# A change to a kernel

A Trainium2 kernel in raw Bass. Each change is traced through the code before it is run; then its result is given, and at the end why.

## The inputs

From the reference program:

~~~python
kernel_name = 'mk_macaron_d1_jaxref_r8_efb70e'
_drawn_inputs = setup_inputs
def setup_inputs(seed: int=0):
    np.random.seed(seed)
    _w = jnp.asarray
    def _L0_attn_setup():
        import jax, jax.numpy as jnp
        import numpy as np
        B, S, D_IN, D_OUT = (4, 256, 128, 128)
        key = jax.random.key(seed)
        k1, k2, k3, k4 = jax.random.split(key, 4)
        scale = 1.0 / np.sqrt(D_IN)
        return {'x': jax.random.normal(k1, (B, S, D_IN), dtype=jnp.float32), 'W_q': jax.random.normal(k2, (D_IN, D_OUT), dtype=jnp.float32) * scale, 'W_k': jax.random.normal(k3, (D_IN, D_OUT), dtype=jnp.float32) * scale, 'W_v': jax.random.normal(k4, (D_IN, D_OUT), dtype=jnp.float32) * scale}
    _L0_attn_in = _L0_attn_setup()
    def _L0_ffn_setup():
        import jax, jax.numpy as jnp
        import numpy as np
        BLOCK = 16
        _GRID = jnp.array([0.0, 0.5, 1.0, 1.5, 2.0, 3.0, 4.0, 6.0], dtype=jnp.float32)
        _MID = jnp.array([0.25, 0.75, 1.25, 1.75, 2.5, 3.5, 5.0], dtype=jnp.float32)
        def fp4_quant_dequant(x):
            shape = x.shape
            xb = x.reshape(shape[:-1] + (shape[-1] // BLOCK, BLOCK))
            scale = jnp.max(jnp.abs(xb), axis=-1, keepdims=True) / 6.0
            scale = jnp.maximum(scale, jnp.float32(1e-12))
            xn = xb / scale
            idx = jnp.searchsorted(_MID, jnp.abs(xn))
            q = _GRID[idx] * jnp.sign(xn) * scale
            return q.reshape(shape)
        def fp4_linear(x, w):
            xq = fp4_quant_dequant(x)
            wq = fp4_quant_dequant(w)
            return jnp.einsum('bsk,nk->bsn', xq, wq)
        key = jax.random.key(seed)
        k1, k2, k3, k4 = jax.random.split(key, 4)
        H, I = (128, 352)
        x = jax.random.normal(k1, (4, 512, H), dtype=jnp.float32)
        w_gate = jax.random.normal(k2, (I, H), dtype=jnp.float32) * 0.02
        w_up = jax.random.normal(k3, (I, H), dtype=jnp.float32) * 0.02
        w_down = jax.random.normal(k4, (H, I), dtype=jnp.float32) * 0.02
        return {'x': x, 'w_gate': w_gate, 'w_up': w_up, 'w_down': w_down}
    _L0_ffn_in = _L0_ffn_setup()
    _d = {'L0_attn_x': _L0_attn_in['x'], 'L0_attn_W_q': _L0_attn_in['W_q'], 'L0_attn_W_k': _L0_attn_in['W_k'], 'L0_attn_W_v': _L0_attn_in['W_v'], 'L0_ffn_w_gate': _L0_ffn_in['w_gate'], 'L0_ffn_w_up': _L0_ffn_in['w_up'], 'L0_ffn_w_down': _L0_ffn_in['w_down']}
    _x0 = _d['L0_attn_x']
    _d['L0_attn_x'] = jax.random.normal(jax.random.fold_in(jax.random.key(seed), 1), (8, 512, 128), dtype=_x0.dtype)
    del _x0
    return _d
def setup_inputs(seed=0):
    import zlib
    import numpy as np
    out = dict(_drawn_inputs(seed))
    spreads = {}
    factors = {'L0_ffn_w_gate': 5.753, 'L0_ffn_w_up': 5.591, 'L0_ffn_w_down': 5.614}
    for name, (base, spread) in spreads.items():
        noise = np.random.default_rng([zlib.crc32(name.encode()), seed]).standard_normal(out[name].shape)
        drawn = base * np.exp(spread * noise) if base else spread * noise
        out[name] = jnp.asarray(drawn.astype(out[name].dtype))
    for name, factor in factors.items():
        out[name] = (out[name] * factor).astype(out[name].dtype)
    return out
~~~

## The kernel

This version passes the check below.

~~~python
from contextlib import ExitStack
import concourse.bass as bass
from concourse import mybir
F32 = mybir.dt.float32
BF16 = mybir.dt.bfloat16
ALU = mybir.AluOpType
ACT = mybir.ActivationFunctionType
AX = mybir.AxisListType
P = 128
BLOCK = 16
EPS = 1e-5
LEAST_SCALE = 1e-12
ROUND_SQUARE = 0.19 * 2.0 ** 22
ROUND_BASE = 1.125 * 2.0 ** 22
TIE_DOWN = 1.0 + 2.0 ** -21
def macaron_kernel(nc, x, W_q, W_k, W_v, w_gate, w_up, w_down, out):
    B, SEQ, D = x.shape
    F = w_gate.shape[0]
    T = SEQ // P
    NB = D // BLOCK
    FB = F // BLOCK
    FC = -(-F // P)
    FLAST = F - (FC - 1) * P
    WR = 88
    WC = F // WR
    PAIRS = 2
    assert D == P and T == 4 and WR * WC == F
    x_v = x.rearrange("b (t p) d -> p (b t) d", p=P)
    out_v = out.rearrange("b (t p) d -> p (b t) d", p=P)
    with ExitStack() as ctx:
        def sb(name, shape, dt=F32):
            return ctx.enter_context(nc.sbuf_tensor(name, shape, dt))
        def bank(name):
            return ctx.enter_context(nc.psum_tensor(name, [P, 512], F32))
        def sem(name):
            return ctx.enter_context(nc.semaphore(name))
        resid = sb("resid", [P, B * T, D])
        ident = sb("ident", [P, P])
        ident_b = sb("ident_b", [P, P], BF16)
        causal = sb("causal", [P, P], BF16)
        minus_half = sb("minus_half", [P, T])
        round_base = sb("round_base", [P, 1])
        w_raw = [sb("w_gate_raw", [P, WC * D]), sb("w_up_raw", [P, WC * D]), sb("w_down_raw", [P, F])]
        w_amax = sb("w_amax", [P, 3, WC * NB])
        w_nscale = sb("w_nscale", [P, 3, WC * NB])
        w_down_scale = sb("w_down_scale", [P, 3, WC * NB])
        w_inv = sb("w_inv", [P, 3, WC * NB])
        w_v = sb("w_v", [P, 3, 512])
        w_sq = sb("w_sq", [P, 3, 512], BF16)
        w_sum = sb("w_sum", [P, 3, 512])
        w_q4 = sb("w_q4", [P, 3, 512])
        wguT = sb("wguT", [P, 2, F])
        wdT = sb("wdT", [P, FC, D])
        qkv_raw = sb("qkv_raw", [P, 3, P])
        qkT = sb("qkT", [P, 2, P])
        w_qk = sb("w_qk", [P, P])
        w_v_sb = qkv_raw[:, 2, :]
        xn = sb("xn", [P, T, D])
        x_amax = sb("x_amax", [P, T * NB])
        x_nscale = sb("x_nscale", [P, T * NB])
        x_down_scale = sb("x_down_scale", [P, T * NB])
        x_inv = sb("x_inv", [P, T * NB])
        x_v4 = sb("x_v4", [P, T * D])
        x_sq = sb("x_sq", [P, T * D], BF16)
        x_sum = sb("x_sum", [P, T * D])
        x_ngrid = sb("x_ngrid", [P, T * D])
        xq = sb("xq", [P, 2, T, D])
        x_magic = sb("x_magic", [P, T * D])
        xqT = sb("xqT", [P, 2, T * P])
        sg = sb("sg", [P, 2, 2, F])
        hid = sb("hid", [P, 2, 2, F])
        h_amax = sb("h_amax", [P, 2, 2 * FB])
        h_down_scale = sb("h_down_scale", [P, 2, 2 * FB])
        h_nscale = sb("h_nscale", [P, 2, 2 * FB])
        h_inv = sb("h_inv", [P, 2, 2 * FB])
        h_v4 = sb("h_v4", [P, 2, 2 * F])
        h_sq = sb("h_sq", [P, 2, 2 * F], BF16)
        h_sum = sb("h_sum", [P, 2, 2 * F])
        h_ngrid = sb("h_ngrid", [P, 2, 2 * F])
        hq = sb("hq", [P, 2, 2, FC * P])
        hqT = sb("hqT", [P, 2, FC * P])
        mixed = sb("mixed", [P, T, P])
        an = sb("an", [P, T, D])
        anT = sb("anT", [P, 2, T * P])
        aqT = sb("aqT", [P, 2, T * P])
        av = sb("av", [P, 2, T, D])
        nmax = sb("nmax", [P, T])
        probs = sb("probs", [P, 2, T * P])
        rowsum = sb("rowsum", [P, 2, T])
        rinv = sb("rinv", [P, 2, T])
        probsT = sb("probsT", [P, 2, T * P])
        b_x = bank("b_x")
        b_g = ctx.enter_context(nc.psum_tensor("b_g", [P, 2, 512], F32))
        b_u = ctx.enter_context(nc.psum_tensor("b_u", [P, 2, 512], F32))
        b_t = ctx.enter_context(nc.psum_tensor("b_t", [P, 2, 512], F32))
        b_d = bank("b_d")
        s_x0 = sem("x0_loaded")
        s_x1 = sem("x1_loaded")
        s_x2 = sem("x_rest_loaded")
        s_w = [sem("w_gate_loaded"), sem("w_up_loaded"), sem("w_down_loaded")]
        s_wqkv = sem("wqkv_loaded")
        s_const = sem("constants_made")
        s_wzero = sem("w_raw_zeroed")
        s_wmath = sem("w_math")
        s_wround = sem("w_round_math")
        s_wv = sem("w_v_ready")
        s_wsq = sem("w_sq_ready")
        s_wq4 = sem("w_q4_ready")
        s_wT = sem("w_transposed")
        s_wcopy = sem("w_copied")
        s_qkT = sem("qk_transposed")
        s_qkTc = sem("qk_copied")
        s_qk = sem("w_qk_done")
        s_qkc = sem("w_qk_copied")
        s_xb = sem("x_scale_math")
        s_xscale = sem("x_scale_ready")
        s_xinv = sem("x_inv_ready")
        s_xv = sem("x_v4_ready")
        s_xsq = sem("x_sq_ready")
        s_xmagic = sem("x_magic_ready")
        s_xsum = sem("x_sum_done")
        s_xgrid = sem("x_grid_ready")
        s_xq = sem("xq_ready")
        s_xT = sem("x_transposed")
        s_xqT = sem("xqT_ready")
        s_gate = sem("gate_done")
        s_up = sem("up_done")
        s_silu = sem("silu_done")
        s_h = sem("hidden_done")
        s_hmath = sem("h_scale_math")
        s_hinv = sem("h_inv_ready")
        s_hns = sem("h_nscale_ready")
        s_hv = sem("h_v4_ready")
        s_hsq = sem("h_sq_ready")
        s_hsum = sem("h_sum_done")
        s_hgrid = sem("h_grid_ready")
        s_hq = sem("hq_ready")
        s_hT = sem("h_transposed")
        s_hqT = sem("hqT_ready")
        s_down = sem("down_done")
        s_ffn = sem("ffn_done")
        s_an = sem("an_ready")
        s_anT = sem("an_transposed")
        s_anTc = sem("anT_ready")
        s_aq = sem("q_done")
        s_aqT = sem("aqT_ready")
        s_avp = sem("v_done")
        s_av = sem("av_ready")
        s_sc = sem("scores_done")
        s_nmax = sem("nmax_ready")
        s_exp = sem("probs_ready")
        s_pT = sem("probs_transposed")
        s_pTc = sem("probsT_ready")
        s_o = sem("mixed_done")
        s_rinv = sem("rinv_ready")
        s_mixed = sem("mixed_scaled")
        s_att = sem("attention_done")
        s_out = sem("stored")
        class LayerNorm:
            def __init__(self, name, rows):
                self.rows = rows
                self.stats = sb(f"{name}_stats", [P, T, 6])
                self.mean_var = sb(f"{name}_mean_var", [P, T, 2])
                self.nmean = sb(f"{name}_nmean", [P, T])
                self.var_eps = sb(f"{name}_var_eps", [P, T])
                self.rstd = sb(f"{name}_rstd", [P, T])
                self.nmean_rstd = sb(f"{name}_nmean_rstd", [P, T])
                self.s_stats = sem(f"{name}_stats_done")
                self.s_mean_var = sem(f"{name}_mean_var_done")
                self.s_var = sem(f"{name}_var_ready")
                self.s_rstd = sem(f"{name}_rstd_math")
                self.s_rows = sem(f"{name}_rows_ready")
        ffn_norm = LayerNorm("ffn_norm", xn)
        att_norm = LayerNorm("att_norm", an)
        block = ctx.enter_context(nc.Block())
        def tiles(b, n=T):
            return resid[:, bass.ds(b * T, n), :]
        NONE = -10
        def steps(step, first, last):
            for k in range(first, last + 1):
                step(k, k)
        def loop(eng, step, first, last, unroll):
            with eng.Fori(first, last + 2 - unroll, unroll) as i:
                for u in range(unroll):
                    step(i + u, first + u)
        def run_layers(eng, first, attend, last, weights):
            for k in (-2, -1, 0):
                first(k, k)
                weights(k)
            steps(first, 1, 1)
            loop(eng, first, 2, B - 3, 2)
            attend(-2, -2, (0, 1, 2))
            steps(first, B - 2, B - 2)
            attend(-2, -2, (3,))
            attend(-1, -1, (0,))
            first(B - 1, B - 1, 0, (0, 1))
            attend(-1, -1, (1,))
            first(B - 1, B - 1, 0, (2,))
            attend(-1, -1, (2,))
            first(B, B, 0, (0, 1))
            attend(-1, -1, (3,))
            first(B, B, 0, (2,))
            attend(0, 0, (0,))
            first(B + 1, B + 1, 0, (0,))
            attend(0, 0, (1,))
            first(B + 1, B + 1, 0, (1, 2))
            attend(0, 0, (2, 3))
            steps(attend, 1, 1)
            loop(eng, attend, 2, B - 3, 2)
            last(-3, -3, 1, (0,))
            attend(B - 2, B - 2, (0,))
            last(-3, -3, 1, (1,))
            attend(B - 2, B - 2, (1,))
            last(-3, -3, 1, (2,))
            attend(B - 2, B - 2, (2, 3))
            last(-2, -2, 1, (0,))
            attend(B - 1, B - 1, (0,))
            last(-2, -2, 1, (1,))
            attend(B - 1, B - 1, (1,))
            last(-2, -2, 1, (2,))
            attend(B - 1, B - 1, (2,))
            last(-1, -1, 1, (0,))
            attend(B - 1, B - 1, (3,))
            last(-1, -1, 1, (1,))
            attend(B, B, (0, 1, 2))
            last(-1, -1, 1, (2,))
            attend(B, B, (3,))
            last(0, 0, 1)
            last(1, 1, None)
            loop(eng, last, 2, B - 3, 2)
            steps(last, B - 2, B + 1)
        def seq(k):
            return 0 <= k < B
        def pair(k):
            return 0 <= k < PAIRS * B
        @block.sync
        def _(sp):
            sp.dma_start(resid[:, 0:T, :], x_v[:, 0:T, :]).then_inc(s_x0, 16)
            sp.wait_ge(s_wzero, 2)
            sp.dma_start(w_raw[0][0:WR, :].rearrange("p (c k) -> p c k", c=WC),
                         w_gate.rearrange("(c p) k -> p c k", p=WR)).then_inc(s_w[0], 16)
            sp.dma_start(w_raw[1][0:WR, :].rearrange("p (c k) -> p c k", c=WC),
                         w_up.rearrange("(c p) k -> p c k", p=WR)).then_inc(s_w[1], 16)
            sp.dma_start(resid[:, T:2 * T, :], x_v[:, T:2 * T, :]).then_inc(s_x1, 16)
            sp.dma_start(w_raw[2][:, :], w_down).then_inc(s_w[2], 16)
            sp.dma_start(resid[:, 2 * T:, :], x_v[:, 2 * T:, :]).then_inc(s_x2, 16)
            for n, w in enumerate((W_q, W_k, W_v)):
                sp.dma_start(qkv_raw[:, n, :], w).then_inc(s_wqkv, 16)
            with sp.Fori(0, B) as b:
                sp.wait_ge(s_ffn, b + B + 1)
                sp.dma_start(out_v[:, bass.ds(b * T, T), :], tiles(b)).then_inc(s_out, 16)
            sp.wait_ge(s_out, 16 * B)
        @block.gpsimd
        def _(pool):
            g = nc.gpsimd
            g.memset(w_raw[0][:, :], 0.0).then_inc(s_wzero, 1)
            g.memset(w_raw[1][:, :], 0.0).then_inc(s_wzero, 1)
            g.memset(minus_half[:, :], -0.5).then_inc(s_const, 1)
            g.memset(round_base[:, :], ROUND_BASE).then_inc(s_const, 1)
            g.memset(ident[:, :], 0.0).then_inc(s_const, 1)
            g.memset(ident_b[:, :], 0.0).then_inc(s_const, 1)
            g.memset(causal[:, :], 0.0).then_inc(s_const, 1)
            g.memset(hq[:, :, :, F:], 0.0).then_inc(s_const, 1)
            pool.wait_ge(s_const, 6)
            for m in (ident, ident_b):
                g.affine_select(out=m[:, :], in_=m[:, :], compare_op=ALU.not_equal, fill=1.0, base=0,
                                pattern=[[-1, P]], channel_multiplier=1).then_inc(s_const, 1)
            g.affine_select(out=causal[:, :], in_=causal[:, :], compare_op=ALU.is_ge, fill=-3.0e38, base=0,
                            pattern=[[-1, P]], channel_multiplier=1).then_inc(s_const, 1)
            def inv_std(norm, n, start):
                pool.wait_ge(norm.s_var, n + 1)
                if not start:
                    pool.wait_ge(norm.s_rows, n)
                g.tensor_tensor(norm.rstd[:, :], norm.var_eps[:, :], minus_half[:, :],
                                ALU.pow).then_inc(norm.s_rstd, 1)
                pool.wait_ge(norm.s_rstd, 2 * n + 1)
                g.tensor_tensor(norm.nmean_rstd[:, :], norm.nmean[:, :], norm.rstd[:, :],
                                ALU.mult).then_inc(norm.s_rstd, 1)
            def x_quotient(n):
                pool.wait_ge(s_xinv, n + 1)
                g.tensor_tensor(x_v4[:, :].rearrange("p (n k) -> p n k", k=BLOCK),
                                xn[:, :, :].rearrange("p t (n k) -> p (t n) k", k=BLOCK),
                                x_inv[:, :].unsqueeze(2).to_broadcast([P, T * NB, BLOCK]),
                                ALU.mult).then_inc(s_xv, 1)
            def x_add_magic(n):
                pool.wait_ge(s_xmagic, n + 1)
                pool.wait_ge(s_xgrid, n)
                g.tensor_tensor(x_sum[:, :], x_magic[:, :], x_v4[:, :], ALU.add).then_inc(s_xsum, 1)
            def x_rescale(n, par, start):
                pool.wait_ge(s_xgrid, n + 1)
                pool.wait_ge(s_xscale, n + 1)
                if not start:
                    pool.wait_ge(s_xT, n - 1)
                g.tensor_tensor(xq[:, par, :, :].rearrange("p t (n k) -> p (t n) k", k=BLOCK),
                                x_ngrid[:, :].rearrange("p (n k) -> p n k", k=BLOCK),
                                x_nscale[:, :].unsqueeze(2).to_broadcast([P, T * NB, BLOCK]),
                                ALU.mult).then_inc(s_xq, 1)
            def h_quotient(n, j):
                pool.wait_ge(s_hinv, n + 1)
                g.tensor_tensor(h_v4[:, j, :].rearrange("p (n k) -> p n k", k=BLOCK),
                                hid[:, j, :, :].rearrange("p t (n k) -> p (t n) k", k=BLOCK),
                                h_inv[:, j, :].unsqueeze(2).to_broadcast([P, 2 * FB, BLOCK]),
                                ALU.mult).then_inc(s_hv, 1)
            def h_rescale(n, j, start):
                pool.wait_ge(s_hgrid, n + 1)
                pool.wait_ge(s_hns, n + 1)
                if not start:
                    pool.wait_ge(s_hT, 2 * n - 2)
                for t in range(2):
                    last = g.tensor_tensor(hq[:, j, t, 0:F].rearrange("p (n k) -> p n k", k=BLOCK),
                                           h_ngrid[:, j, t * F:(t + 1) * F].rearrange("p (n k) -> p n k", k=BLOCK),
                                           h_nscale[:, j, t * FB:(t + 1) * FB].unsqueeze(2)
                                           .to_broadcast([P, FB, BLOCK]), ALU.mult)
                last.then_inc(s_hq, 1)
            def ffn(base):
                def step(b, k, lead=0, parts=(0, 1, 2)):
                    n = base + b
                    xn_, xk = n + (lead or 0), k + lead if lead is not None else NONE
                    if 0 in parts:
                        if pair(2 * k - 3):
                            h_rescale(2 * n - 3, 1, base == 0 and k == 2)
                        if seq(xk + 1):
                            x_quotient(xn_ + 1)
                        if pair(2 * k - 1):
                            h_quotient(2 * n - 1, 1)
                    if 1 in parts:
                        if seq(xk + 1):
                            x_add_magic(xn_ + 1)
                        if seq(xk + 2):
                            inv_std(ffn_norm, xn_ + 2, base == 0 and xk == -2)
                    if 2 in parts:
                        if pair(2 * k - 2):
                            h_rescale(2 * n - 2, 0, base == 0 and k == 1)
                        if seq(xk + 1):
                            x_rescale(xn_ + 1, (xk + 1) % 2, base == 0 and xk < 1)
                        if pair(2 * k):
                            h_quotient(2 * n, 0)
                return step
            def att_step(b, k, parts=range(T)):
                if seq(k + 2) and 1 in parts:
                    inv_std(att_norm, b + 2, k == -2)
                if seq(k - 1) and 3 in parts:
                    pool.wait_ge(s_mixed, b)
                    g.tensor_tensor(tiles(b - 1), tiles(b - 1), mixed[:, :, :], ALU.add).then_inc(s_att, 1)
            run_layers(pool, ffn(0), att_step, ffn(B), lambda k: None)
        @block.scalar
        def _(act):
            s = nc.scalar
            def w_square(m):
                act.wait_ge(s_wv, m + 1)
                n = F if m == 2 else WC * D
                s.activation(w_sq[:, m, 0:n], w_v[:, m, 0:n], ACT.Square, scale=ROUND_SQUARE ** 0.5).then_inc(s_wsq, 1)
            def w_copy(m):
                act.wait_ge(s_wT, m + 1)
                if m < 2:
                    s.activation(wguT[:, m, :], b_g[:, m, 0:F], ACT.Copy).then_inc(s_wcopy, 1)
                else:
                    s.activation(wdT[:, 0:FC - 1, :], b_t[:, 0, 0:(FC - 1) * P].rearrange("p (c n) -> p c n", n=P),
                                 ACT.Copy, scale=0.5).then_inc(s_wcopy, 1)
                    s.activation(wdT[0:FLAST, FC - 1, :], b_t[0:FLAST, 0, (FC - 1) * P:FC * P],
                                 ACT.Copy, scale=0.5).then_inc(s_wcopy, 1)
            def normalise(norm, n, b):
                act.wait_ge(norm.s_rstd, 2 * n + 2)
                for t in range(T):
                    last = s.activation(norm.rows[:, t, :], resid[:, bass.ds(b * T + t, 1), :], ACT.Identity,
                                        bias=norm.nmean_rstd[:, t:t + 1], scale=norm.rstd[:, t:t + 1])
                last.then_inc(norm.s_rows, 1)
            def x_scales(n):
                act.wait_ge(s_xb, 2 * n + 2)
                act.wait_ge(s_xq, n)
                s.activation(x_nscale[:, :], x_down_scale[:, :], ACT.Copy, scale=-1.0 / TIE_DOWN).then_inc(s_xscale, 1)
            def h_scales(n, j, start):
                act.wait_ge(s_hmath, 2 * n + 2)
                if not start:
                    act.wait_ge(s_hq, n - 1)
                s.activation(h_nscale[:, j, :], h_down_scale[:, j, :], ACT.Copy, scale=-1.0 / TIE_DOWN).then_inc(s_hns, 1)
            def x_square(n):
                act.wait_ge(s_xv, n + 1)
                s.activation(x_sq[:, :], x_v4[:, :], ACT.Square, scale=ROUND_SQUARE ** 0.5).then_inc(s_xsq, 1)
            def x_round_number(n):
                act.wait_ge(s_xsq, n + 1)
                act.wait_ge(s_xgrid, n)
                s.activation(x_magic[:, :], x_sq[:, :], ACT.Identity, bias=round_base[:, :]).then_inc(s_xmagic, 1)
            def x_copy(n, par, start):
                act.wait_ge(s_xT, n + 1)
                if not start:
                    act.wait_ge(s_up, 2 * n - 2)
                s.activation(xqT[:, par, :], b_x[:, :], ACT.Copy).then_inc(s_xqT, 1)
            def silu(n, j, start):
                act.wait_ge(s_gate, n + 1)
                if not start:
                    act.wait_ge(s_h, n - 1)
                s.activation(sg[:, j, :, :], b_g[:, :, 0:F], ACT.Silu).then_inc(s_silu, 1)
            def h_square(n, j):
                act.wait_ge(s_hv, n + 1)
                s.activation(h_sq[:, j, :], h_v4[:, j, :], ACT.Square, scale=ROUND_SQUARE ** 0.5).then_inc(s_hsq, 1)
            def h_copy(n, start):
                for t in range(2):
                    act.wait_ge(s_hT, 2 * n + t + 1)
                    if not start:
                        act.wait_ge(s_down, 2 * n - 1 + t)
                    s.activation(hqT[:, t, :], b_t[:, t, 0:FC * P], ACT.Copy).then_inc(s_hqT, 1)
            def ffn_finish(n, b):
                act.wait_ge(s_down, 4 * n + 4)
                s.activation(tiles(b), b_d[:, :].rearrange("p (t d) -> p t d", t=T), ACT.Copy).then_inc(s_ffn, 1)
            def ffn(base):
                def step(b, k, lead=0, parts=(0, 1, 2)):
                    g = base + b
                    gx, xk = g + (lead or 0), k + lead if lead is not None else NONE
                    start = base == 0
                    if 0 in parts:
                        if pair(2 * k - 1):
                            h_scales(2 * g - 1, 1, start and k == 1)
                        if seq(xk + 1):
                            x_scales(gx + 1)
                        if seq(k):
                            silu(2 * g, 0, start and k == 0)
                    if 1 in parts:
                        if seq(xk + 1):
                            x_square(gx + 1)
                            x_round_number(gx + 1)
                        if pair(2 * k - 3):
                            h_copy(2 * g - 3, False)
                        if pair(2 * k - 1):
                            h_square(2 * g - 1, 1)
                        if seq(k):
                            silu(2 * g + 1, 1, start and k == 0)
                    if 2 in parts:
                        if seq(xk + 2):
                            if xk >= -1:
                                act.wait_ge(s_xv, gx + 2)
                            normalise(ffn_norm, gx + 2, b + lead + 2)
                        if pair(2 * k - 3):
                            ffn_finish(g - 2, b - 2)
                        if seq(k):
                            h_scales(2 * g, 0, start and k == 0)
                        if pair(2 * k - 2):
                            h_copy(2 * g - 2, start and k == 1)
                        if seq(k + 1):
                            x_copy(g + 1, (k + 1) % 2, start and k < 1)
                        if seq(k):
                            h_square(2 * g, 0)
                return step
            def weights(k):
                if k == -2:
                    w_square(0)
                elif k == -1:
                    w_square(1)
                    w_copy(0)
                    w_copy(1)
                else:
                    w_square(2)
                    w_copy(2)
                    act.wait_ge(s_qkT, 1)
                    s.activation(qkT[:, :, :], b_d[:, 0:2 * P].rearrange("p (m n) -> p m n", n=P),
                                 ACT.Copy).then_inc(s_qkTc, 1)
                    act.wait_ge(s_qk, 1)
                    s.activation(w_qk[:, :], b_d[:, 0:P], ACT.Copy, scale=float(D) ** -0.5).then_inc(s_qkc, 1)
            def att_step(b, k, parts=range(T)):
                for i in parts:
                    n = 4 * b + i
                    if seq(k):
                        act.wait_ge(s_nmax, n + 1)
                        if k > 0 or i >= 2:
                            act.wait_ge(s_pT, n - 1)
                        if i == 0 and k >= 2:
                            act.wait_ge(s_rinv, b - 1)
                        w = (i + 1) * P
                        s.activation(probs[:, i % 2, 0:w], b_g[:, i % 2, 0:w], ACT.Exp, bias=nmax[:, i:i + 1],
                                     accum_out=rowsum[:, k % 2, i:i + 1]).then_inc(s_exp, 1)
                    if seq(k + 1):
                        nxt = (k + 1) % 2
                        if i == 0:
                            act.wait_ge(s_anT, b + 2)
                            if k >= 1:
                                act.wait_ge(s_sc, 4 * b)
                                act.wait_ge(s_avp, b)
                            s.activation(anT[:, nxt, :], b_x[:, :], ACT.Copy).then_inc(s_anTc, 1)
                        if i == 1:
                            act.wait_ge(s_aq, b + 2)
                            s.activation(aqT[:, nxt, :], b_x[:, :], ACT.Copy).then_inc(s_aqT, 1)
                        if i == 3:
                            act.wait_ge(s_avp, b + 2)
                            if k >= 1:
                                act.wait_ge(s_o, 4 * b)
                            s.activation(av[:, nxt, :, :], b_x[:, :].rearrange("p (t d) -> p t d", t=T),
                                         ACT.Copy).then_inc(s_av, 1)
                    if i == 2 and seq(k - 1):
                        par = (k - 1) % 2
                        act.wait_ge(s_o, 4 * b)
                        act.wait_ge(s_rinv, b)
                        act.wait_ge(s_att, b - 1)
                        for t in range(T):
                            last = s.activation(mixed[:, t, :], b_t[:, par, t * P:(t + 1) * P], ACT.Copy,
                                                scale=rinv[:, par, t:t + 1])
                        last.then_inc(s_mixed, 1)
            run_layers(act, ffn(0), att_step, ffn(B), weights)
        @block.vector
        def _(dve):
            v = nc.vector
            def blocks(ap):
                return ap.rearrange("p (n k) -> p n k", k=BLOCK)
            def spread(ap, n):
                return ap.unsqueeze(2).to_broadcast([P, n, BLOCK])
            def w_quantise(m):
                n = F if m == 2 else WC * D
                c = n // BLOCK
                dve.wait_ge(s_w[m], 16)
                v.tensor_reduce(w_amax[:, m, 0:c], blocks(w_raw[m][:, 0:n]), AX.X, ALU.max,
                                apply_absolute_value=True).then_inc(s_wmath, 1)
                dve.wait_ge(s_wmath, 3 * m + 1)
                v.tensor_scalar(w_down_scale[:, m, 0:c], w_amax[:, m, 0:c], TIE_DOWN / 6.0, LEAST_SCALE,
                                ALU.mult, ALU.max)
                v.tensor_scalar(w_nscale[:, m, 0:c], w_amax[:, m, 0:c], 1.0 / 6.0, LEAST_SCALE,
                                ALU.mult, ALU.max).then_inc(s_wmath, 1)
                dve.wait_ge(s_wmath, 3 * m + 2)
                v.reciprocal(w_inv[:, m, 0:c], w_down_scale[:, m, 0:c]).then_inc(s_wmath, 1)
                dve.wait_ge(s_wmath, 3 * m + 3)
                v.tensor_tensor(blocks(w_v[:, m, 0:n]), blocks(w_raw[m][:, 0:n]), spread(w_inv[:, m, 0:c], c),
                                ALU.mult).then_inc(s_wv, 1)
            def w_round(m):
                n = F if m == 2 else WC * D
                c = n // BLOCK
                dve.wait_ge(s_wsq, m + 1)
                v.scalar_tensor_tensor(w_sum[:, m, 0:n], w_sq[:, m, 0:n], ROUND_BASE, w_v[:, m, 0:n],
                                       ALU.add, ALU.add).then_inc(s_wround, 1)
                dve.wait_ge(s_wround, 2 * m + 1)
                v.scalar_tensor_tensor(w_v[:, m, 0:n], w_sq[:, m, 0:n], ROUND_BASE, w_sum[:, m, 0:n],
                                       ALU.add, ALU.subtract).then_inc(s_wround, 1)
                dve.wait_ge(s_wround, 2 * m + 2)
                v.scalar_tensor_tensor(blocks(w_q4[:, m, 0:n]), blocks(w_v[:, m, 0:n]), -1.0,
                                       spread(w_nscale[:, m, 0:c], c), ALU.mult, ALU.mult).then_inc(s_wq4, 1)
            def moments(norm, b):
                for t in range(T):
                    last = v.bn_stats(norm.stats[:, t, :], resid[:, bass.ds(b * T + t, 1), :])
                last.then_inc(norm.s_stats, 1)
            def mean_variance(norm):
                for t in range(T):
                    last = v.bn_aggr(norm.mean_var[:, t, :], norm.stats[:, t, :])
                last.then_inc(norm.s_mean_var, 1)
            def var_plus_eps(norm, n, start):
                dve.wait_ge(norm.s_mean_var, n + 1)
                if not start:
                    dve.wait_ge(norm.s_rstd, 2 * n)
                v.tensor_scalar(norm.nmean[:, :], norm.mean_var[:, :, 0], -1.0, None, ALU.mult)
                v.tensor_scalar(norm.var_eps[:, :], norm.mean_var[:, :, 1], EPS, None, ALU.add).then_inc(norm.s_var, 1)
            def x_largest(n):
                dve.wait_ge(ffn_norm.s_rows, n + 1)
                v.tensor_reduce(x_amax[:, :], xn[:, :, :].rearrange("p t (n k) -> p (t n) k", k=BLOCK), AX.X,
                                ALU.max, apply_absolute_value=True).then_inc(s_xb, 1)
            def x_down(n):
                dve.wait_ge(s_xb, 2 * n + 1)
                dve.wait_ge(s_xscale, n)
                v.tensor_scalar(x_down_scale[:, :], x_amax[:, :], TIE_DOWN / 6.0, LEAST_SCALE,
                                ALU.mult, ALU.max).then_inc(s_xb, 1)
            def x_inverse(n):
                dve.wait_ge(s_xb, 2 * n + 2)
                dve.wait_ge(s_xv, n)
                v.reciprocal(x_inv[:, :], x_down_scale[:, :]).then_inc(s_xinv, 1)
            def hidden(n, j):
                dve.wait_ge(s_silu, n + 1)
                dve.wait_ge(s_up, n + 1)
                v.tensor_tensor(hid[:, j, :, :], sg[:, j, :, :], b_u[:, :, 0:F], ALU.mult).then_inc(s_h, 1)
            def h_largest(n, j):
                dve.wait_ge(s_h, n + 1)
                v.tensor_reduce(h_amax[:, j, :], hid[:, j, :, :].rearrange("p t (n k) -> p (t n) k", k=BLOCK), AX.X,
                                ALU.max, apply_absolute_value=True).then_inc(s_hmath, 1)
            def h_down(n, j, start):
                dve.wait_ge(s_hmath, 2 * n + 1)
                if not start:
                    dve.wait_ge(s_hns, n - 1)
                v.tensor_scalar(h_down_scale[:, j, :], h_amax[:, j, :], TIE_DOWN / 6.0, LEAST_SCALE,
                                ALU.mult, ALU.max).then_inc(s_hmath, 1)
            def h_inverse(n, j, start):
                dve.wait_ge(s_hmath, 2 * n + 2)
                if not start:
                    dve.wait_ge(s_hv, n - 1)
                v.reciprocal(h_inv[:, j, :], h_down_scale[:, j, :]).then_inc(s_hinv, 1)
            def x_take_magic(n):
                dve.wait_ge(s_xsum, n + 1)
                dve.wait_ge(s_xq, n)
                v.tensor_tensor(x_ngrid[:, :], x_magic[:, :], x_sum[:, :], ALU.subtract).then_inc(s_xgrid, 1)
            def h_add_magic(n, j):
                dve.wait_ge(s_hsq, n + 1)
                v.scalar_tensor_tensor(h_sum[:, j, :], h_sq[:, j, :], ROUND_BASE, h_v4[:, j, :],
                                       ALU.add, ALU.add).then_inc(s_hsum, 1)
            def h_take_magic(n, j, start):
                dve.wait_ge(s_hsum, n + 1)
                if not start:
                    dve.wait_ge(s_hq, n - 1)
                v.scalar_tensor_tensor(h_ngrid[:, j, :], h_sq[:, j, :], ROUND_BASE, h_sum[:, j, :],
                                       ALU.add, ALU.subtract).then_inc(s_hgrid, 1)
            def ffn(base):
                def step(b, k, lead=0, parts=(0, 1, 2)):
                    g = base + b
                    gx, xk = g + (lead or 0), k + lead if lead is not None else NONE
                    x1, x2 = seq(xk + 1), seq(xk + 2)
                    start = base == 0 and k == 1
                    h1, r0, h0 = pair(2 * k - 1), pair(2 * k - 2), pair(2 * k)
                    if 0 in parts:
                        if h1:
                            hidden(2 * g - 1, 1)
                        if x1:
                            x_largest(gx + 1)
                        if h1:
                            h_largest(2 * g - 1, 1)
                        if x1:
                            x_down(gx + 1)
                        if h1:
                            h_down(2 * g - 1, 1, start)
                        if x1:
                            x_inverse(gx + 1)
                        if h1:
                            h_inverse(2 * g - 1, 1, start)
                    if 1 in parts:
                        if r0:
                            h_add_magic(2 * g - 2, 0)
                        if x2:
                            if base == 0:
                                if k == -2:
                                    dve.wait_ge(s_x0, 16)
                                elif k == -1:
                                    dve.wait_ge(s_x1, 16)
                                elif k == 0:
                                    dve.wait_ge(s_x2, 16)
                            else:
                                dve.wait_ge(s_att, b + lead + 3)
                            moments(ffn_norm, b + lead + 2)
                            dve.wait_ge(ffn_norm.s_stats, gx + 3)
                        if r0:
                            h_take_magic(2 * g - 2, 0, start)
                        if x2:
                            mean_variance(ffn_norm)
                    if 2 in parts:
                        if h0:
                            hidden(2 * g, 0)
                        if x2:
                            var_plus_eps(ffn_norm, gx + 2, base == 0 and xk == -2)
                        if h0:
                            h_largest(2 * g, 0)
                        if base == 0 and k == -1:
                            w_quantise(1)
                        if h0:
                            h_down(2 * g, 0, base == 0 and k == 0)
                        if x1:
                            x_take_magic(gx + 1)
                        if h0:
                            h_inverse(2 * g, 0, base == 0 and k == 0)
                        if h1:
                            h_add_magic(2 * g - 1, 1)
                            h_take_magic(2 * g - 1, 1, start)
                return step
            def weights(k):
                if k == -2:
                    w_quantise(0)
                elif k == -1:
                    w_round(0)
                    w_round(1)
                else:
                    w_quantise(2)
                    w_round(2)
            def normalise(norm, n, b):
                dve.wait_ge(norm.s_rstd, 2 * n + 2)
                for t in range(T):
                    last = v.tensor_scalar(norm.rows[:, t, :], resid[:, bass.ds(b * T + t, 1), :].rearrange("p o d -> p (o d)"),
                                           norm.rstd[:, t:t + 1], norm.nmean_rstd[:, t:t + 1], ALU.mult, ALU.add)
                last.then_inc(norm.s_rows, 1)
            def probs_copy(n, i, start):
                dve.wait_ge(s_pT, n + 1)
                if not start:
                    dve.wait_ge(s_o, n - 1)
                w = (i + 1) * P
                v.tensor_copy(probsT[:, i % 2, 0:w], b_u[:, i % 2, 0:w]).then_inc(s_pTc, 1)
            def att_step(b, k, parts=range(T)):
                for i in parts:
                    n = 4 * b + i
                    if seq(k):
                        dve.wait_ge(s_sc, n + 1)
                        if k > 0:
                            dve.wait_ge(s_exp, n - 3)
                        if i == 1 and seq(k + 2):
                            dve.wait_ge(att_norm.s_stats, b + 3)
                        v.tensor_reduce(nmax[:, i:i + 1], b_g[:, i % 2, 0:(i + 1) * P], AX.X, ALU.max,
                                        negate=True).then_inc(s_nmax, 1)
                    elif i == 1 and seq(k + 2):
                        dve.wait_ge(att_norm.s_stats, b + 3)
                    if i == 0 and seq(k - 1):
                        probs_copy(n - 1, 3, False)
                    elif i > 0 and seq(k):
                        probs_copy(n - 1, i - 1, k == 0 and i <= 2)
                    if i == 0 and seq(k + 2):
                        dve.wait_ge(s_ffn, b + 3)
                        moments(att_norm, b + 2)
                    if i == 1 and seq(k + 2):
                        mean_variance(att_norm)
                        var_plus_eps(att_norm, b + 2, k == -2)
                    if i == 3 and seq(k + 2):
                        if k >= -1:
                            dve.wait_ge(s_anT, b + 2)
                        normalise(att_norm, b + 2, b + 2)
                    if i == 1 and seq(k - 1):
                        par = (k - 1) % 2
                        dve.wait_ge(s_exp, 4 * b)
                        if k >= 3:
                            dve.wait_ge(s_mixed, b - 2)
                        v.reciprocal(rinv[:, par, :], rowsum[:, par, :]).then_inc(s_rinv, 1)
            run_layers(dve, ffn(0), att_step, ffn(B), weights)
        @block.tensor
        def _(pe):
            t_ = nc.tensor
            pe.wait_ge(s_const, 9)
            def w_transpose(m):
                pe.wait_ge(s_wq4, m + 1)
                if m < 2:
                    for c in range(WC):
                        last = t_.transpose(b_g[:, m, c * WR:(c + 1) * WR], w_q4[0:WR, m, c * D:(c + 1) * D],
                                            ident[0:WR, 0:WR])
                else:
                    for c in range(FC):
                        r = P if c < FC - 1 else FLAST
                        last = t_.transpose(b_t[0:r, 0, c * P:(c + 1) * P], w_q4[:, m, c * P:c * P + r], ident[:, :])
                last.then_inc(s_wT, 1)
            def weights(k):
                if k == -1:
                    w_transpose(0)
                    w_transpose(1)
                    pe.wait_ge(s_wcopy, 2)
                elif k == 0:
                    w_transpose(2)
                    pe.wait_ge(s_wqkv, 48)
                    for m in range(2):
                        last = t_.transpose(b_d[:, m * P:(m + 1) * P], qkv_raw[:, m, :], ident[:, :])
                    last.then_inc(s_qkT, 1)
                    pe.wait_ge(s_qkTc, 1)
                    t_.matmul(b_d[:, 0:P], qkT[:, 0, :], qkT[:, 1, :], start=True, stop=True).then_inc(s_qk, 1)
                    pe.wait_ge(s_wcopy, 4)
                    pe.wait_ge(s_qkc, 1)
            def x_transpose(n, par, start):
                pe.wait_ge(s_xq, n + 1)
                if not start:
                    pe.wait_ge(s_xqT, n)
                for t in range(T):
                    last = t_.transpose(b_x[:, t * P:(t + 1) * P], xq[:, par, t, :], ident[:, :])
                last.then_inc(s_xT, 1)
            def gate(n, j, g, par, start):
                if j == 0:
                    pe.wait_ge(s_xqT, g + 1)
                if not start:
                    pe.wait_ge(s_silu, n)
                for t in range(2):
                    c = 2 * j + t
                    last = t_.matmul(b_g[:, t, 0:F], xqT[:, par, c * P:(c + 1) * P], wguT[:, 0, :], start=True, stop=True)
                last.then_inc(s_gate, 1)
            def up(n, j, par, start):
                if not start:
                    pe.wait_ge(s_h, n)
                for t in range(2):
                    c = 2 * j + t
                    last = t_.matmul(b_u[:, t, 0:F], xqT[:, par, c * P:(c + 1) * P], wguT[:, 1, :], start=True, stop=True)
                last.then_inc(s_up, 1)
            def h_transpose(n, j, start):
                pe.wait_ge(s_hq, n + 1)
                for t in range(2):
                    if not start:
                        pe.wait_ge(s_hqT, 2 * n - 1 + t)
                    for c in range(FC):
                        last = t_.transpose(b_t[:, t, c * P:(c + 1) * P], hq[:, j, t, c * P:(c + 1) * P], ident[:, :])
                    last.then_inc(s_hT, 1)
            def down(n, j, g, b):
                for t in range(2):
                    if j == 0 and t == 0 and not (isinstance(g, int) and g == 0):
                        pe.wait_ge(s_ffn, g)
                    i = 2 * j + t
                    at = b_d[:, i * P:(i + 1) * P]
                    t_.matmul(at, ident[:, :], resid[:, bass.ds(b * T + i, 1), :], start=True, stop=False)
                    pe.wait_ge(s_hqT, 2 * n + t + 1)
                    for c in range(FC):
                        r = P if c < FC - 1 else FLAST
                        last = t_.matmul(at, hqT[0:r, t, c * P:(c + 1) * P], wdT[0:r, c, :],
                                         start=False, stop=(c == FC - 1))
                    last.then_inc(s_down, 1)
            def ffn(base):
                def step(b, k, lead=0, parts=(0, 1, 2)):
                    g = base + b
                    start = base == 0
                    if 0 in parts:
                        if seq(k):
                            gate(2 * g, 0, g, k % 2, start and k == 0)
                            up(2 * g, 0, k % 2, start and k == 0)
                        if pair(2 * k - 3):
                            h_transpose(2 * g - 3, 1, False)
                    if 1 in parts:
                        if seq(k):
                            gate(2 * g + 1, 1, g, k % 2, False)
                        if pair(2 * k - 3):
                            down(2 * g - 3, 1, g - 2, b - 2)
                    if 2 in parts:
                        if seq(k):
                            up(2 * g + 1, 1, k % 2, False)
                        if pair(2 * k - 2):
                            h_transpose(2 * g - 2, 0, start and k == 1)
                        if seq(k + 1):
                            x_transpose(g + 1, (k + 1) % 2, start and k == -1)
                        if pair(2 * k - 2):
                            down(2 * g - 2, 0, g - 1, b - 1)
                return step
            def scores(n, i, par, b, first):
                if i == 0:
                    pe.wait_ge(s_aqT, b + 1)
                if not first:
                    pe.wait_ge(s_exp, n - 1)
                w = (i + 1) * P
                t_.matmul(b_g[:, i % 2, 0:w], aqT[:, par, i * P:(i + 1) * P], anT[:, par, 0:w], start=True, stop=False)
                t_.matmul(b_g[:, i % 2, i * P:w], ident_b[:, :], causal[:, :], start=False,
                          stop=True).then_inc(s_sc, 1)
            def probs_transpose(n, i, first):
                pe.wait_ge(s_exp, n + 1)
                if not first:
                    pe.wait_ge(s_pTc, n - 1)
                for c in range(i + 1):
                    last = t_.transpose(b_u[:, i % 2, c * P:(c + 1) * P], probs[:, i % 2, c * P:(c + 1) * P],
                                        ident[:, :])
                last.then_inc(s_pT, 1)
            def mix(n, i, par, b, first):
                pe.wait_ge(s_pTc, n + 1)
                if i == 0:
                    pe.wait_ge(s_av, b + 1)
                    if not first:
                        pe.wait_ge(s_mixed, b - 1)
                for c in range(i + 1):
                    last = t_.matmul(b_t[:, par, i * P:(i + 1) * P], probsT[:, i % 2, c * P:(c + 1) * P],
                                     av[:, par, c, :], start=(c == 0), stop=(c == i))
                last.then_inc(s_o, 1)
            def att_step(b, k, parts=range(T)):
                nxt = (k + 1) % 2
                for i in parts:
                    n = 4 * b + i
                    if k == -1 and i == 0:
                        pe.wait_ge(s_xqT, B)
                    elif k == -1 and i == 3:
                        pe.wait_ge(s_silu, PAIRS * B)
                    elif k == 0 and i == 1:
                        pe.wait_ge(s_h, PAIRS * B)
                    elif k == 0 and i == 2:
                        pe.wait_ge(s_hqT, 4 * B)
                    if i < 3 and seq(k):
                        scores(n + 1, i + 1, k % 2, b, k == 0 and i == 0)
                    if i == 0 and seq(k - 1):
                        probs_transpose(n - 1, 3, False)
                    elif i > 0 and seq(k):
                        probs_transpose(n - 1, i - 1, k == 0 and i <= 2)
                    if i < 2 and seq(k - 1):
                        mix(n - 2, i + 2, (k - 1) % 2, b - 1, False)
                    elif i >= 2 and seq(k):
                        mix(n - 2, i - 2, k % 2, b, k < 2)
                    if seq(k + 1):
                        if i == 0:
                            pe.wait_ge(att_norm.s_rows, b + 2)
                            if k >= 0:
                                pe.wait_ge(s_av, b + 1)
                            for t in range(T):
                                last = t_.transpose(b_x[:, t * P:(t + 1) * P], an[:, t, :], ident[:, :])
                            last.then_inc(s_anT, 1)
                        if i == 1:
                            pe.wait_ge(s_anTc, b + 2)
                            t_.matmul(b_x[:, :], w_qk[:, :], anT[:, nxt, :], start=True, stop=True).then_inc(s_aq, 1)
                        if i == 2:
                            pe.wait_ge(s_aqT, b + 2)
                            for t in range(T):
                                last = t_.matmul(b_x[:, t * P:(t + 1) * P], anT[:, nxt, t * P:(t + 1) * P], w_v_sb,
                                                 start=True, stop=True)
                            last.then_inc(s_avp, 1)
                        if i == 3:
                            scores(n + 1, 0, nxt, b + 1, k == -1)
            last_ffn = ffn(B)
            def ffn_after_attention(b, k, lead=0, parts=(0, 1, 2)):
                if k == -1:
                    pe.wait_ge(s_av, B)
                elif k == 0:
                    pe.wait_ge(s_exp, 4 * B)
                    pe.wait_ge(s_pTc, 4 * B)
                elif k == 1:
                    pe.wait_ge(s_mixed, B)
                last_ffn(b, k, lead, parts)
            run_layers(pe, ffn(0), att_step, ffn_after_attention, weights)
_INS = ["L0_attn_x", "L0_attn_W_q", "L0_attn_W_k", "L0_attn_W_v", "L0_ffn_w_gate", "L0_ffn_w_up", "L0_ffn_w_down"]
def kernel(**inputs):
    import numpy as np
    import concourse.bacc as bacc
    from concourse import mybir as mb
    from concourse.bass_utils import run_bass_kernel_spmd
    nc = bacc.Bacc("TRN2", target_bir_lowering=False, num_devices=1)
    arrays, args = {}, []
    for name in _INS:
        a = np.ascontiguousarray(inputs[name])
        arrays[name] = a
        args.append(nc.dram_tensor(name, a.shape, mb.dt.from_np(a.dtype), kind="ExternalInput").ap())
    x = inputs["L0_attn_x"]
    out = nc.dram_tensor("out", tuple(x.shape), mb.dt.from_np(np.dtype("float32")), kind="ExternalOutput").ap()
    macaron_kernel(nc, *args, out)
    r = run_bass_kernel_spmd(nc, [arrays], core_ids=[0])
    return r.results[0]["out"]
~~~

## The check

Each version is built for the chip and then run in the instruction-level simulator with its race detector on. The run must end, and the outputs must be finite and agree with the reference within bounds. A version can fail by a data race, a semaphore race, a deadlock, NaN or inf, wrong values, a read of memory that it has not written, or a refusal by the build. The simulator fills memory that was never written with NaN and refuses most reads of bytes that still belong to an earlier tile. The race detector takes semaphore waits and drains, with what follows from them, as order. Queue order serves between TensorE's matmuls and transposes, except in the row-tile case below; on another engine it does not order a compute instruction's write after an earlier compute instruction's read, whatever the distance. It also counts as data races, when nothing orders them, two engines on one PSUM bank and 32-partition quadrant, reads included; two matmuls from different row tiles of one tiling mode into one bank and quadrant; and two Pool instructions in which different Q7 cores both read or both write the same 16 partitions, the cores being counted from each operand's start partition. A wait on an engine's compute instruction covers its earlier compute instructions. Most reads of SBUF or PSUM bytes last written under another tensor's name are refused, padding included.

## Change 1, to the kernel above

~~~diff
--- before.py
+++ after.py
@@ -206,26 +206,29 @@
             first(B + 1, B + 1, 0, (1, 2))
             attend(0, 0, (2, 3))
             steps(attend, 1, 1)
+            last(-3, -3, 1, (0, 1))
             loop(eng, attend, 2, B - 3, 2)
-            last(-3, -3, 1, (0,))
+            last(-3, -3, 1, (2,))
             attend(B - 2, B - 2, (0,))
-            last(-3, -3, 1, (1,))
+            last(-2, -2, 1, (0,))
             attend(B - 2, B - 2, (1,))
-            last(-3, -3, 1, (2,))
-            attend(B - 2, B - 2, (2, 3))
-            last(-2, -2, 1, (0,))
+            last(-2, -2, 1, (1,))
+            attend(B - 2, B - 2, (2,))
+            last(-2, -2, 1, (2,))
+            attend(B - 2, B - 2, (3,))
+            last(-1, -1, 1, (0,))
             attend(B - 1, B - 1, (0,))
-            last(-2, -2, 1, (1,))
+            last(-1, -1, 1, (1,))
             attend(B - 1, B - 1, (1,))
-            last(-2, -2, 1, (2,))
+            last(-1, -1, 1, (2,))
             attend(B - 1, B - 1, (2,))
-            last(-1, -1, 1, (0,))
+            last(-2, -2, 3, (0,))
             attend(B - 1, B - 1, (3,))
-            last(-1, -1, 1, (1,))
+            last(-2, -2, 3, (1,))
             attend(B, B, (0, 1, 2))
-            last(-1, -1, 1, (2,))
+            last(-2, -2, 3, (2,))
             attend(B, B, (3,))
-            last(0, 0, 1)
+            last(0, 0, None)
             last(1, 1, None)
             loop(eng, last, 2, B - 3, 2)
             steps(last, B - 2, B + 1)
~~~

### Trace

1. The diff, hunk by hunk, all inside `run_layers`, so every engine with a stream there (Pool, Act, DVE, PE) changes:
- `last(-3, -3, 1, (0, 1))` is added before the Fori over `attend` 2..5; its part 2 stays after that loop. Touched: `ffn_norm` tiles, `s_stats`, `s_mean_var`, `s_var`, `s_rstd`.
- The k=-2 and k=-1 lead-1 calls are issued one slot earlier around `attend(B-2)` and `attend(B-1)`; touched: x quantisation, `xq`, `b_x`, `s_att`.
- Three `last(-2, -2, 3, ...)` parts are added, and `last(0, 0, 1)` becomes `last(0, 0, None)`.
No buffer or shape is new. B=8, T=4, base=8 for `last`.

2. Does the lead-3 call cover the stage removed from k=0? With k=-2, lead=3, xk=1: normalisation of sequence 3 and quantisation of sequence 2. The old call k=0, lead=1 also had xk=1. Indices: gx=8-2+3=9, old 8+0+1=9. The remaining k=0 work (gate, up, silu, `x_transpose(9)`) depends on k only. With `None`, xk=-10, both seq tests are false, and `b + lead + 2` is never evaluated. Coverage is equal.

3. Can `x_rescale(10, 0)` overwrite `xq` slot 0 before it is transposed? It waits `s_xT >= 9`. `x_transpose(8)` gives the ninth increment and sits in part 2 of `last(-1, -1, 1)`, which every stream now places before the lead-3 call. That wait is both satisfiable and sufficient.

4. Does `x_transpose(8)` in the earlier slot touch `b_x` while attention uses it? Attention fills `b_x` only under `seq(k + 1)`, so the last use is `attend(6)`, part 3, copied by Act with `s_av` reaching 8. `ffn_after_attention` at k=-1 executes `pe.wait_ge(s_av, B)`. Closed by that wait.

5. Are residual tiles ready for the earlier `moments`? The DVE waits `s_att >= b + lead + 3`: 1, 2, 3 and 4 for sequences 0 to 3. Pool raises `s_att` in `attend(k)`, part 3, k>=1, to 1 before the new pre-loop call and to 5 by the end of the loop. In data terms each read is covered.

6. Split of the k=-3 call, stream by stream, xk=-2:
- Pool, part 1: `if seq(xk + 2): inv_std(ffn_norm, xn_ + 2, ...)`, with xn_=8-3+1=6, so n=8. Its first line is `pool.wait_ge(norm.s_var, n + 1)`, that is 9.
- DVE, part 1: `moments`, `mean_variance`; neither increments `s_var`.
- DVE, part 2: `var_plus_eps(ffn_norm, gx + 2, ...)`, whose second instruction does `.then_inc(norm.s_var, 1)`.
Act and PE have nothing in parts 0 and 1.

7. What is `ffn_norm.s_var` when Pool arrives? The first FFN runs `var_plus_eps` for n=0..7, hence 8. Only DVE part 2 of the k=-3 call makes 9. Part 2 is now issued after the whole Fori, while Pool's wait is issued before the Fori. Pool therefore stands still until the DVE has finished `attend(2)` to `attend(5)`.

8. Can the DVE finish those trips without Pool? First trip, k=2, b=2. Part 1: `var_plus_eps(att_norm, 4, False)` waits `att_norm.s_rstd >= 8`. Pool's `inv_std(att_norm, n)` for n=0..3 ran in `attend(-2)` to `attend(1)`, two increments each, so 8 is there. Part 3: `normalise(att_norm, 4, 4)` executes `dve.wait_ge(norm.s_rstd, 2 * n + 2)`, that is 10. Increments 9 and 10 come from Pool's `inv_std(att_norm, b + 2, ...)` in `attend(2)`, part 1, behind the blocked wait.

9. Is there another producer or a bypass? `att_norm.s_rstd` is incremented only in `inv_std` on Pool. The Trainium skill's PSUM page describes the Vector and GpSimd queues as strict FIFO, so neither stream reaches past its blocked instruction. The cycle is closed: Pool needs `ffn_norm.s_var` 9 from the DVE after the loop; the DVE needs `att_norm.s_rstd` 10 from Pool inside the loop. In the former order both halves were after the loop, and `attend(6)` has `seq(8)` false, so no attention norm lay between them.

10. Could a race surface before the stall? The only new work issued ahead of it is DVE `moments` on sequence 0, ordered by `s_att >= 1`, followed by the `s_stats >= 9` wait and `mean_variance`. `mean_var` was last read by `var_plus_eps(ffn_norm, 7)`; DVE `x_largest(7)` later waited `s_rows` 8, which follows Act's wait on Pool's `s_rstd`, itself after `s_var` 8. Ordered.

11. Weighing: the index, slot and `b_x` changes hold. The split of the k=-3 call leaves Pool and DVE waiting on each other at the first loop trip, on every schedule and independent of data. The forecast is a deadlock.

Verdict before the run: it deadlocks (chance of passing: 2 in 100).

### Result

The version deadlocked.

~~~text
DeadlockException: Deadlock detected!
simulate(): machine quiescent with 9 timeline(s) still parked — deadlock:
  Core 0: PL waits for DVE, DVE waits for PL.
  The program has branches, so an instruction said to be still to come may never run.
  Core 0: PL is stuck at I-344 (EventSemaphore, just before kernel.py:277): ffn_norm_var_ready (Sem166) is 8 and must be >= 9. DVE I-2647 (TensorScalarPtr, kernel.py:549) would add 1, but comes 51 instructions after I-2533, where DVE is stuck; 5 more instructions would add to it.
  Core 0: DVE is stuck at I-2533 (TensorScalarPtr, kernel.py:668): att_norm_rstd_math (Sem172) is 8 and must be >= 10. PL I-359 (TensorTensor, kernel.py:277) would add 1, but comes 7 instructions after I-344, where PL is stuck; 3 more instructions would add to it.
  Core 0: SP is stuck at I-4585 (FusedRegOps, just before kernel.py:254): ffn_done (Sem146) is 8 and must be >= 9. ACT I-1525 (Activation, kernel.py:408) would add 1, but comes 159 instructions after I-1216, where ACT is stuck; 5 more instructions would add to it.
  Core 0: ACT is stuck at I-1216 (RegisterAlu, just before kernel.py:472): nmax_ready (Sem155) is 12 and must be >= 13. DVE I-2443 (TensorReduce, kernel.py:686) adds 1 on each pass of its loop, and DVE is stuck in that loop at I-
~~~

## Trying a fix

Steps 6 to 9 found this fault: `ffn_norm_var_ready` stays 8 for PL's 9, and `att_norm_rstd_math` 8 for DVE's 10. The repair must issue part 2 of the k=-3 call before the loop. Later splits hold no attention norm between parts 1 and 2.

~~~diff
--- before.py
+++ after.py
@@ -207,7 +207,6 @@
             attend(0, 0, (2, 3))
             steps(attend, 1, 1)
-            last(-3, -3, 1, (0, 1))
+            last(-3, -3, 1)
             loop(eng, attend, 2, B - 3, 2)
-            last(-3, -3, 1, (2,))
             attend(B - 2, B - 2, (0,))
             last(-2, -2, 1, (0,))
~~~

The DVE now raises `ffn_norm.s_var` to 9 before its first loop trip, so Pool passes `inv_std` and can serve `attend(2)`. The new risk is the earlier `normalise` into `xn`: `s_rstd` 18 follows `x_quotient(7)` and, through `s_var` 9, `x_largest(7)`. Sequence 0 is final at `s_att` 1, and counts stay equal. Later splits have only attention parts without a norm between Pool's wait and its producer. A pass is likely; a fault hidden behind the stall remains possible. Chance of passing: 92 in 100.

The patched version passed the check.

The pass confirms that the stall is gone and that no second fault was hidden behind it in the simulator; the patched version was not run on a chip. The patch cures the fault and adds no wait, but gives up the placement of part 2 after the loop. "The repair must issue part 2 of the k=-3 call before the loop" is too strong: moving part 1 back after the loop would also put Pool's wait and its producer on one side.

## Why change 1 failed

The rule is that a wait must not stand before work which its own producer needs to get past. It comes from the code's waits together with the skill's PSUM page, which gives both queues as strict FIFO. A chip would therefore hang too; not run there.

The trace in hindsight. The forecast was right. Steps 6 to 9 decided it. Step 1 is false in "issued one slot earlier": the k=-2 part 0 call moves from after `attend(B - 2, B - 2, (2, 3))` to after `attend(B - 2, B - 2, (0,))`, past parts 1, 2 and 3, so three attention parts; the k=-1 part 0 call also moves three. Nothing later rests on that number. The patched version keeps the rest of the new order in `run_layers`, so its pass settles, for the simulator, what steps 2 to 5 hold on lead 3, `xq`, `b_x` and `s_att`.

To carry over. When a multi-part pipeline step is split around a loop or any other work, check for each engine which part holds the producer of every wait issued before that work, and whether the work itself needs the blocked engine.
